# A change to a kernel

A Trainium2 kernel in Tile for eight cores. Each change is traced through the code before it is run; then its result is given, and at the end why.

## The inputs

From the reference program:

~~~python
kernel_name = 'mk_adj_resnorm_d2_adj_512_f27567'
~~~

The reference program's inputs, by name, type and shape, before any split over the cores:

~~~text
x: bfloat16 [128, 128, 512]
adj: bfloat16 [128, 128, 128]
L0_gnn_W: bfloat16 [512, 1024]
L1_gnn_W1: bfloat16 [1024, 512]
L1_gnn_b1: bfloat16 [1024]
L1_gnn_gamma: bfloat16 [1024]
L1_gnn_beta: bfloat16 [1024]
L1_gnn_W2: bfloat16 [512, 1024]
L1_gnn_b2: bfloat16 [512]
~~~

## The kernel

This version passes the check below.

~~~python
import concourse.bass as bass
import concourse.tile as tile
from concourse import mybir
from concourse import replica_groups as rg
from concourse.libnrt import PhysicalAddress
from contextlib import ExitStack, nullcontext
BF = mybir.dt.bfloat16
F32 = mybir.dt.float32
ALU = mybir.AluOpType
ACTF = mybir.ActivationFunctionType
AX = mybir.AxisListType
ENG = mybir.EngineType
NB = 16
SIZES = (4, 4, 4, 2, 2)
STARTS = tuple(sum(SIZES[:g]) for g in range(len(SIZES)))
NG = len(SIZES)
BATCHES = ((0, 2), (2, 2), (4, 2), (6, 2), (8, 2), (10, 1), (11, 1), (12, 1), (13, 1), (14, 1), (15, 1))
IN_DRAM = 6
P = 128
F = 512
H = 1024
CORES = 8
def input_shard_spec():
    c = ("core_a", "core_b", "hbm")
    return {"x": (c, None, None), "adj": (c, None, None)}
def kernel(tc, ins, outs):
    nc = tc.nc
    x, adj = ins["x"], ins["adj"]
    W, W1, b1 = ins["L0_gnn_W"], ins["L1_gnn_W1"], ins["L1_gnn_b1"]
    gamma, beta = ins["L1_gnn_gamma"], ins["L1_gnn_beta"]
    W2, b2 = ins["L1_gnn_W2"], ins["L1_gnn_b2"]
    out = outs[0]
    pe, dve, act, pool, sp = nc.tensor, nc.vector, nc.scalar, nc.gpsimd, nc.sync
    recv = [nc.dram_tensor(f"recv{i}", [CORES, P, n, F], BF) for i, (_, n) in enumerate(BATCHES[:IN_DRAM])]
    with ExitStack() as es:
        const = es.enter_context(tc.sbuf_pool(name="const", bufs=1))
        work = es.enter_context(tc.sbuf_pool(name="work", bufs=2))
        small = es.enter_context(tc.sbuf_pool(name="small", bufs=4))
        psum = es.enter_context(tc.psum_pool(name="psum", bufs=2))
        def span(g):
            return slice(STARTS[g], STARTS[g] + SIZES[g])
        zero = const.tile([P, F], BF, name="zero")
        dve.memset(zero[:], 0.0)
        ident = const.tile([P, P], BF, name="ident")
        pool.memset(ident[:], 0.0)
        pool.affine_select(out=ident[:], in_=ident[:], compare_op=ALU.not_equal, fill=1.0, base=0, pattern=[[-1, P]], channel_multiplier=1)
        meanw = const.tile([P, 1], BF, name="meanw")
        dve.memset(meanw[:], 1.0 / H)
        ones = const.tile([P, 1], BF, name="ones")
        dve.memset(ones[:], 1.0)
        epsc = const.tile([P, 1], F32, name="epsc")
        dve.memset(epsc[:], 1e-5)
        act.activation(small.tile([P, 1], F32, name="rs")[:], epsc[:], ACTF.Sqrt)
        An = [const.tile([P, SIZES[g], P], BF, name=f"An{g}") for g in range(NG)]
        AT = [const.tile([P, SIZES[g], P], BF, name=f"AT{g}") for g in range(NG)]
        xn = [const.tile([P, SIZES[g], F], BF, name=f"xn{g}") for g in range(NG)]
        xT = [const.tile([P, 4, SIZES[g] * P], BF, name=f"xT{g}") for g in range(NG)]
        WT = const.tile([P, 2, 2, 4, 256], BF, name="WT")
        W1T = const.tile([P, 2, 4, F], BF, name="W1T")
        W2T = const.tile([P, 8, F], BF, name="W2T")
        W2c = W2T
        vec = const.tile([24, P], BF, name="vec")
        b2B = const.tile([P, F], BF, name="b2B")
        xr = x.rearrange("b n f -> (b n) f")
        ar = adj.rearrange("b i j -> (b i) j")
        def rows(g):
            return slice(STARTS[g] * P, (STARTS[g] + SIZES[g]) * P)
        def load_A(eng, g):
            eng.dma_start(out=An[g][:], in_=adj[span(g)].rearrange("b i j -> i b j"))
        def load_AT(g):
            sp.dma_start_transpose(out=AT[g][:].rearrange("j b i -> j (b i)"), in_=ar[rows(g), :])
        def load_x(eng, g):
            eng.dma_start(out=xn[g][:], in_=x[span(g)].rearrange("b n f -> n b f"))
        def load_xT(g):
            sp.dma_start_transpose(out=xT[g][:], in_=xr[rows(g), :])
        def load_W(ab, oh):
            sp.dma_start_transpose(out=WT[:, ab, oh], in_=W[oh * 256 : (oh + 1) * 256, ab * F : (ab + 1) * F])
        def load_xT0(half):
            cols = slice(half * 2 * P, (half + 1) * 2 * P)
            sp.dma_start_transpose(out=xT[0][:, :, cols], in_=xr[cols, :])
        load_xT0(0)
        load_W(0, 0)
        load_xT0(1)
        load_A(sp, 0)
        load_W(0, 1)
        load_x(sp, 0)
        load_W(1, 0)
        load_W(1, 1)
        load_AT(0)
        load_A(sp, 1)
        load_xT(1)
        load_x(sp, 1)
        load_AT(1)
        for i, v in enumerate((b1, gamma, beta)):
            sp.dma_start(out=vec[i * 8 : (i + 1) * 8, :], in_=v.rearrange("(k p) -> k p", p=P))
        sp.dma_start(out=b2B[:], in_=b2[:].unsqueeze(0).to_broadcast([P, F]))
        for i in range(2):
            sp.dma_start_transpose(out=W1T[:, i], in_=W1[i * F : (i + 1) * F, :])
        sp.dma_start_transpose(out=W2T[:], in_=W2[:, :])
        for g in range(2, NG):
            load_A(sp, g)
            load_AT(g)
            load_xT(g)
            load_x(sp, g)
        def mm(o, l, r, start, stop):
            pe.matmul(o, l, r, start=start, stop=stop, skip_group_check=True)
        def warm(n):
            for i in range(n):
                wp = psum.tile([P, F], F32, tag="z", name="wp")
                mm(wp[:], zero[:, 0:P], zero[:], True, True)
        def vectors():
            vp = psum.tile([P, 24], BF, tag="tr", name="vp")
            pe.transpose(vp[:], vec[:], ident[0:24, 0:24])
            b1f = const.tile([P, 8], F32, name="b1f")
            act.copy(b1f[:], vp[:, 0:8])
            gaf = const.tile([P, 8], F32, name="gaf")
            act.copy(gaf[:], vp[:, 8:16])
            gb = const.tile([P, 8, 2], BF, name="gb")
            act.mul(gb[:, :, 0], vp[:, 8:16], 1.0 / H)
            act.copy(gb[:, :, 1], vp[:, 16:24])
            act.mul(b2B[:], b2B[:], 0.5)
            return b1f, gaf, gb
        def weights2(done):
            cp = psum.tile([P, 4, 2], F32, tag="y", name="cp")
            for q in range(4):
                for k in range(8):
                    mm(cp[:, q, :], W2T[:, k, q * P : (q + 1) * P], gb[:, k, :], k == 0, k == 7)
            cols = const.tile([P, 4, 2], BF, name="cols")
            act.copy(cols[:], cp[:])
            w2g = work.tile([P, 2, F], F32, name="w2g", bufs=1)
            with tc.issue_after(last_relu[-1].ins):
                for k in (6, 7):
                    act.mul(w2g[:, k - 6, :], W2T[:, k, :], gaf[:, k : k + 1])
            yield
            mp = psum.tile([P, F], F32, tag="y", name="mp")
            for q in range(4):
                mm(mp[:, q * P : (q + 1) * P], cols[:, q, 0:1].to_broadcast([P, P]), ident[:], True, True)
            mpf = const.tile([P, F], F32, name="mpf")
            act.copy(mpf[:], mp[:])
            for k in range(8):
                if k >= 6:
                    pool.tensor_tensor(W2c[:, k, :], w2g[:, k - 6, :], mpf[:], ALU.subtract)
                else:
                    dve.scalar_tensor_tensor(W2c[:, k, :], W2T[:, k, :], gaf[:, k : k + 1], mp[:], ALU.mult, ALU.subtract)
            bp = psum.tile([P, F], F32, tag="y", name="bp")
            for q in range(4):
                mm(bp[:, q * P : (q + 1) * P], cols[:, q, 1:2].to_broadcast([P, P]), ident[:], True, True)
            b2g = const.tile([P, F], BF, name="b2g")
            act.copy(b2g[:], bp[:])
            done.append(b2g)
            yield
        def prep(g, ATn, PT):
            n = SIZES[g]
            early = g < 2
            eng = dve
            deg = small.tile([P, n], F32, name="deg")
            Hn = work.tile([P, n, P], BF, name="Hn")
            HT = work.tile([P, n, P], BF, name="HT")
            ddeg = work.tile([P, n, P], BF, name="ddeg", bufs=1)
            ddn = work.tile([P, n, P], BF, name="ddn")
            def diag_deg(sums):
                dve.tensor_scalar(deg[:], sums, 1e-6, None, ALU.max)
                dve.reciprocal(deg[:], deg[:])
                for b in range(n):
                    eng.tensor_scalar(ddeg[:, b, :], ident[:], deg[:, b : b + 1], None, ALU.mult)
            def scaled_A():
                ap = psum.tile([P, n, P], F32, tag="tr", name="ap")
                for b in range(n):
                    mm(ap[:, b, :], An[g][:, b, :], ddeg[:, b, :], True, True)
                ATn[g] = work.tile([P, n, P], BF, name="ATn")
                act.copy(ATn[g][:], ap[:])
            if early:
                dve.tensor_reduce(deg[:], An[g][:], AX.X, ALU.add)
                diag_deg(deg[:])
                yield
                scaled_A()
            behind = tc.issue_after(last[-1].ins) if g in (1, 2) else nullcontext()
            with behind:
                dve.tensor_scalar(Hn[:], An[g][:], 0.0, None, ALU.not_equal)
                dve.tensor_scalar(HT[:], AT[g][:], 0.0, None, ALU.not_equal)
            yield
            dp = psum.tile([P, 3, n], F32, tag="tr", name="dp")
            for b in range(n):
                if not early:
                    mm(dp[:, 0, b : b + 1], AT[g][:, b, :], ones[:], True, True)
                mm(dp[:, 1, b : b + 1], Hn[:, b, :], ones[:], True, True)
                mm(dp[:, 2, b : b + 1], HT[:, b, :], AT[g][:, b, 0:1], True, True)
            with tc.high_priority():
                if not early:
                    diag_deg(dp[:, 0, :])
                rbe = small.tile([P, n], F32, name="rbe")
                dve.tensor_scalar(rbe[:], dp[:, 1, :], 1.0, None, ALU.max)
                dve.reciprocal(rbe[:], rbe[:])
                rdn = small.tile([P, n], F32, name="rdn")
                dve.tensor_scalar(rdn[:], dp[:, 2, :], 1e-37, None, ALU.max)
                dve.reciprocal(rdn[:], rdn[:])
                dve.scalar_tensor_tensor(rdn[:], dp[:, 2, :], 0.0, rdn[:], ALU.is_gt, ALU.mult)
                for b in range(n):
                    eng.tensor_scalar(ddn[:, b, :], ident[:], rdn[:, b : b + 1], None, ALU.mult)
            yield
            if not early:
                scaled_A()
            hp = psum.tile([P, n, P], F32, tag="tr", name="hp")
            for b in range(n):
                mm(hp[:, b, :], Hn[:, b, :], ddn[:, b, :], True, True)
            HTD = work.tile([P, n, P], BF, name="HTD")
            for b in range(n):
                act.mul(HTD[:, b, :], hp[:, b, :], rbe[:, b : b + 1])
            yield
            gp = psum.tile([P, n, P], F32, tag="tr", name="gp")
            for b in range(n):
                mm(gp[:, b, :], HT[:, b, :], HTD[:, b, :], True, True)
            PT[g] = work.tile([P, n, P], BF, name="PT", bufs=3)
            act.copy(PT[g][:], gp[:])
            yield
        def layer_norm(dst, s):
            st = small.tile([P, 6], F32, name="st")
            dve.bn_stats(st[:], s)
            mv = small.tile([P, 2], F32, name="mv")
            dve.bn_aggr(mv[:], st[:])
            rs = small.tile([P, 1], F32, name="rs")
            act.activation(rs[:], mv[:, 1:2], ACTF.Sqrt, bias=epsc[:])
            dve.reciprocal(rs[:], rs[:])
            dve.tensor_scalar(dst, s, mv[:, 0:1], rs[:], ALU.subtract, ALU.mult)
        def agg(g, b, ATn):
            tp = psum.tile([P, 4, P], F32, tag="tr", name="tp")
            for k in range(4):
                mm(tp[:, k, :], xn[g][:, b, k * P : (k + 1) * P], ATn[:, b, :], True, True)
            aT = work.tile([P, 4, P], BF, name="aT", bufs=4)
            act.copy(aT[:], tp[:])
            return aT
        def dense0_x(g, b, op, oh):
            for k in range(4):
                mm(op[:].rearrange("n (h o) -> n h o", h=2)[:, oh], xT[g][:, k, b * P : (b + 1) * P], WT[:, 0, oh, k, :], k == 0 and oh.start == 0, False)
        def dense0_a(b, aT, op, oh):
            for k in range(4):
                mm(op[:].rearrange("n (h o) -> n h o", h=2)[:, oh], aT[:, k, :], WT[:, 1, oh, k, :], False, k == 3)
        def finish0(g, b, op, x1, x1h):
            s = work.tile([P, F], BF, name="s")
            last.append(dve.scalar_tensor_tensor(s[:], op[:], 0.0, xn[g][:, b, :], ALU.max, ALU.add))
            layer_norm(x1[:, b, :], s[:])
            pool.tensor_tensor(x1h[:, b, :], x1[:, b, :], b2B[:], ALU.add)
        whole = slice(0, 2)
        last_relu = []
        last = []
        def project(b, x1, PT, pxT):
            tp = psum.tile([P, 4, P], F32, tag="tr", name="tp")
            for k in range(4):
                mm(tp[:, k, :], x1[:, b, k * P : (k + 1) * P], PT[:, b, :], True, True)
            act.copy(pxT[:, :, b, :], tp[:])
        def hidden(h, n, pxT, rT, ts):
            qT = ts[1]
            zp = psum.tile([P, n * P], F32, tag="z", name="zp")
            for k in range(4):
                mm(zp[:], W1T[:, h // 4, k, h % 4 * P : (h % 4 + 1) * P], pxT[:, k].rearrange("d b n -> d (b n)"), k == 0, k == 3)
            last_relu.append(act.activation(rT[:, h, :], zp[:], ACTF.Relu, bias=b1f[:, h : h + 1]))
            adder = pool if n == 4 else dve
            if h % 2:
                act.square(qT[:, h, :], rT[:, h, :])
            else:
                dve.tensor_tensor(qT[:, h, :], rT[:, h, :], rT[:, h, :], ALU.mult)
            if h % 2:
                adder.tensor_tensor(ts[0][:, h // 2, :], rT[:, h - 1, :], rT[:, h, :], ALU.add)
                dve.tensor_tensor(qT[:, h // 2, :], qT[:, h - 1, :], qT[:, h, :], ALU.add)
            if h % 4 == 3:
                for t, eng in zip(ts, (adder, dve)):
                    eng.tensor_tensor(t[:, h // 2, :], t[:, h // 2, :], t[:, h // 2 - 1, :], ALU.add)
            if h == 7:
                for t, eng in zip(ts, (adder, dve)):
                    eng.tensor_tensor(t[:, 0, :], t[:, 1, :], t[:, 3, :], ALU.add)
        def stats_mm(g, ts):
            n = SIZES[g]
            sq = psum.tile([P, 2, n], F32, tag="tr", name="sq")
            for i in range(2):
                for b in range(n):
                    mm(sq[:, i, b : b + 1], ts[i][:, 0, b * P : (b + 1) * P], meanw[:], True, True)
            m2 = small.tile([P, n], F32, name="m2")
            act.square(m2[:], sq[:, 0, :])
            var = small.tile([P, n], F32, name="var")
            dve.tensor_tensor(var[:], sq[:, 1, :], m2[:], ALU.subtract)
            dve.tensor_scalar(var[:], var[:], 0.0, None, ALU.max)
            rs = small.tile([P, n], F32, name="rs2")
            act.activation(rs[:], var[:], ACTF.Sqrt, bias=epsc[:])
            dve.reciprocal(rs[:], rs[:])
            return rs
        def second(b, rT, mid):
            yp = psum.tile([P, F], F32, tag="y", name="yp")
            for h in range(8):
                mm(yp[:], rT[:, h, b * P : (b + 1) * P], W2c[:, h, :], h == 0, h == 7)
                if h + 1 in mid:
                    mid[h + 1]()
            return yp
        def scale2(b, yp, rs):
            t = work.tile([P, F], BF, name="t")
            dve.scalar_tensor_tensor(t[:], yp[:], rs[:, b : b + 1], b2g[:], ALU.mult, ALU.add)
            return t
        def finish2(b, t, PT, x1h, o):
            fp = psum.tile([P, F], F32, tag="o", name="fp")
            mm(fp[:], PT[:, b, :], t[:], True, True)
            s = work.tile([P, F], BF, name="s2")
            dve.scalar_tensor_tensor(s[:], x1h[:, b, :], 2.0, fp[:], ALU.mult, ALU.add)
            layer_norm(o, s[:])
        land = [const.tile([P, CORES - 1, n, F], BF, name=f"land{i}") for i, (_, n) in enumerate(BATCHES[IN_DRAM:])]
        places = [t[:] for t in recv + land]
        with tc.collective(replica_groups=[list(range(CORES))], shared_outs=places, sems=len(BATCHES)) as cc:
            def phys(arm, r):
                return PhysicalAddress.from_phys(
                    rg.logical_to_physical_core_id(arm.logical - arm.logical % CORES + r, arm.node_id_4), node_id=arm.node_id_4
                )
            def exchange(i, o):
                first, count = BATCHES[i]
                if i < IN_DRAM:
                    buf = recv[i][1:].rearrange("r p k f -> p r k f")
                else:
                    buf = land[i - IN_DRAM][:]
                for arm in tc.SwitchCoreId([ENG.Pool, ENG.SP]):
                    r = arm.logical % CORES
                    root = phys(arm, 0)
                    if r:
                        cc.remote_dma(
                            recv[i][r] if i < IN_DRAM else buf[:, r - 1],
                            o[:],
                            remote_sem=cc.sems[i],
                            pid=root.pnc,
                            routing_id=root.rid,
                            dma_engine_mask=rg.get_dma_mask_from_physical(arm.pa.phys, root.phys),
                        )
                        continue
                    n = sum(
                        bin(rg.get_dma_mask_from_physical(phys(arm, q).phys, root.phys)).count("1") for q in range(1, CORES)
                    )
                    acquired = recv[i][1:] if i < IN_DRAM else buf
                    cc.wait_entry_barrier(synchronizes=[acquired])
                    sp.dma_start(out=out[first : first + count].rearrange("k p f -> p k f"), in_=o[:])
                    cc.wait_inc(cc.sems[i], n, acquire=[acquired])
                    rest = out.rearrange("(r i) p f -> r i p f", i=NB)[1:, first : first + count]
                    for k in range(count):
                        sp.dma_start(out=rest[:, k].rearrange("r p f -> p r f"), in_=buf[:, :, k])
            x1, x1h, ATn, PT, pxT, rT, rs, ts = ({} for _ in range(8))
            def begin0(g):
                n = SIZES[g]
                x1[g] = work.tile([P, n, F], BF, name="x1")
                x1h[g] = work.tile([P, n, F], BF, name="x1h", bufs=3)
                pxT[g] = work.tile([P, 4, n, P], BF, name="pxT")
            aTs = {}
            def ahead(g, b):
                if b == 0:
                    begin0(g)
                aTs[g, b] = agg(g, b, ATn[g])
            def L0(graphs, nxt, fill):
                for (g, b), n in zip(graphs, graphs[1:] + [nxt]):
                    op = psum.tile([P, F], F32, tag="o", name="op")
                    dense0_x(g, b, op, whole)
                    if n:
                        ahead(*n)
                    fill()
                    dense0_a(b, aTs.pop((g, b)), op, whole)
                    finish0(g, b, op, x1[g], x1h[g])
                    fill()
            def first_L0(ready, fill):
                begin0(0)
                n = SIZES[0]
                op = [psum.tile([P, F], F32, tag="oy"[b // 2], name=f"op{b}") for b in range(n)]
                for b in range(n):
                    dense0_x(0, b, op[b], slice(0, 1))
                for b in range(n):
                    dense0_x(0, b, op[b], slice(1, 2))
                    if b == 1:
                        ready()
                aT = [agg(0, 0, ATn[0]), agg(0, 1, ATn[0])]
                for h in range(2):
                    for b in range(2):
                        dense0_a(b, aT[b], op[b], slice(h, h + 1))
                        if h:
                            finish0(0, b, op[b], x1[0], x1h[0])
                            aT.append(agg(0, b + 2, ATn[0]))
                            fill()
                for b in range(2, n):
                    dense0_a(b, aT[b], op[b], whole)
                    finish0(0, b, op[b], x1[0], x1h[0])
                    fill()
            def HID(g, at):
                n = SIZES[g]
                rT[g] = work.tile([P, 8, n * P], BF, name="rT")
                qT = work.tile([P, 8, n * P], BF, name="qT", bufs=1)
                ts[g] = [work.tile([P, 4, n * P], BF, name="tr", bufs=1), qT]
                for h in range(8):
                    hidden(h, n, pxT[g], rT[g], ts[g])
                    if h in at:
                        at[h]()
            def norm(g):
                def f():
                    rs[g] = stats_mm(g, ts[g])
                return f
            os_, leave = {}, []
            def send():
                for f in leave:
                    f()
                leave.clear()
            pend = []
            def close():
                if not pend:
                    return
                g, b, t = pend.pop()
                i = STARTS[g] + b
                (batch,) = [k for k, (f, n) in enumerate(BATCHES) if f <= i < f + n]
                first, count = BATCHES[batch]
                if i == first:
                    os_[batch] = work.tile([P, count, F], BF, name=f"o{count}", bufs=4 if count == 1 else 2)
                finish2(b, t, PT[g], x1h[g], os_[batch][:, i - first, :])
                if i == first + count - 1:
                    leave.append(lambda: exchange(batch, os_[batch]))
            def Y(g, b, mid={}, after=lambda: None):
                yp = second(b, rT[g], mid)
                if g not in rs:
                    norm(g)()
                with tc.high_priority():
                    t = scale2(b, yp, rs[g])
                after()
                close()
                pend.append((g, b, t))
            def pairs(g, sl=slice(0, None)):
                return [(g, b) for b in range(SIZES[g])][sl]
            def proj(g, b):
                return lambda: project(b, x1[g], PT[g], pxT[g])
            preps = [prep(g, ATn, PT) for g in range(NG)]
            def step(*gs):
                def f():
                    for g in gs:
                        next(preps[g], None)
                return f
            with tc.manual_schedule(engines={ENG.PE, ENG.Pool}):
                def run(*fs):
                    def f():
                        for h in fs:
                            h()
                    return f
                def turns(*fs):
                    it = iter(fs)
                    return lambda: next(it, lambda: None)()
                vecs = []
                nothing = lambda: None
                def run(*fs):
                    def f():
                        for h in fs:
                            h()
                    return f
                def turns(*fs):
                    it = iter(fs)
                    return lambda: next(it, lambda: None)()
                got, b2s = [], []
                nothing = lambda: None
                step(0)()
                warm(9)
                first_L0(
                    step(0),
                    turns(run(step(0), step(1)), step(1), nothing, run(step(0), lambda: ahead(1, 0))),
                )
                got = []
                L0(
                    pairs(1, slice(0, 3)),
                    (1, 3),
                    turns(
                        step(0, 1),
                        lambda: got.append(vectors()),
                        proj(0, 0),
                        proj(0, 1),
                        proj(0, 2),
                        proj(0, 3),
                    ),
                )
                b1f, gaf, gb = got[0]
                w2 = weights2(b2s)
                HID(0, {0: step(1), 1: step(2), 2: lambda: next(w2), 3: step(1, 2), 5: lambda: next(w2), 6: step(2)})
                (b2g,) = b2s
                L0([(1, 3), (2, 0)], (2, 1), turns(nothing, step(2)))
                Y(0, 0, after=proj(1, 0))
                Y(0, 1, after=proj(1, 1))
                Y(0, 2, after=run(proj(1, 2), proj(1, 3)))
                Y(0, 3, after=send)
                HID(1, {0: close, 2: send})
                L0(pairs(2, slice(1, 4)), None, turns(nothing, step(3, 4), nothing, step(3, 4)))
                norm(1)()
                Y(1, 0, after=proj(2, 0))
                Y(1, 1, after=run(proj(2, 1), step(3)))
                Y(1, 2, after=run(proj(2, 2), proj(2, 3)))
                Y(1, 3, after=send)
                HID(2, {0: close, 1: step(4), 2: send, 4: step(3), 6: lambda: ahead(3, 0)})
                L0(pairs(3), None, turns(nothing, step(4)))
                Y(2, 0, {5: proj(3, 0)})
                Y(2, 1, {5: proj(3, 1)})
                HID(3, {0: close, 3: send, 6: lambda: ahead(4, 0)})
                L0(pairs(4), None, nothing)
                norm(3)()
                Y(2, 2, {5: proj(4, 0)})
                Y(2, 3, {5: proj(4, 1)}, send)
                HID(4, {0: run(close, send)})
                Y(3, 0)
                Y(3, 1)
                send()
                norm(4)()
                Y(4, 0, {6: close})
                send()
                Y(4, 1, {6: close})
                send()
                close()
                send()
~~~

## The check

Each version is built for the chip and then run in the instruction-level simulator with its race detector on. The run must end, and the outputs must be finite and agree with the reference within bounds. A version can fail by a data race, a semaphore race, a deadlock, NaN or inf, wrong values, a read of memory that it has not written, or a refusal by the build. The simulator fills memory that was never written with NaN and refuses most reads of bytes that still belong to an earlier tile. Tile gives a tile its slot at its first write; tiles of one tag take their slots in the order in which the code first writes them, while other ready work may be reordered; a deadlock over slots is found when the kernel is built. The race detector takes semaphore waits and drains, with what follows from them, as order. Queue order serves between TensorE's matmuls and transposes, except in the row-tile case below; on another engine it does not order a compute instruction's write after an earlier compute instruction's read, whatever the distance. It also counts as data races, when nothing orders them, two engines on one PSUM bank and 32-partition quadrant, reads included; two matmuls from different row tiles of one tiling mode into one bank and quadrant; and two Pool instructions in which different Q7 cores both read or both write the same 16 partitions, the cores being counted from each operand's start partition. A wait on an engine's compute instruction covers its earlier compute instructions. Most reads of SBUF or PSUM bytes last written under another tensor's name are refused, padding included.

## Change 1, to the kernel above

~~~diff
--- before.py
+++ after.py
@@ -86,6 +86,7 @@
         load_x(sp, 0)
         load_W(1, 0)
         load_W(1, 1)
+        sp.dma_start(out=b2B[:], in_=b2[:].unsqueeze(0).to_broadcast([P, F]))
         load_AT(0)
         load_A(sp, 1)
         load_xT(1)
@@ -93,7 +94,6 @@
         load_AT(1)
         for i, v in enumerate((b1, gamma, beta)):
             sp.dma_start(out=vec[i * 8 : (i + 1) * 8, :], in_=v.rearrange("(k p) -> k p", p=P))
-        sp.dma_start(out=b2B[:], in_=b2[:].unsqueeze(0).to_broadcast([P, F]))
         for i in range(2):
             sp.dma_start_transpose(out=W1T[:, i], in_=W1[i * F : (i + 1) * F, :])
         sp.dma_start_transpose(out=W2T[:], in_=W2[:, :])
@@ -118,7 +118,6 @@
             gb = const.tile([P, 8, 2], BF, name="gb")
             act.mul(gb[:, :, 0], vp[:, 8:16], 1.0 / H)
             act.copy(gb[:, :, 1], vp[:, 16:24])
-            act.mul(b2B[:], b2B[:], 0.5)
             return b1f, gaf, gb
         def weights2(done):
             cp = psum.tile([P, 4, 2], F32, tag="y", name="cp")
@@ -200,6 +199,7 @@
             yield
             if not early:
                 scaled_A()
+                yield
             hp = psum.tile([P, n, P], F32, tag="tr", name="hp")
             for b in range(n):
                 mm(hp[:, b, :], Hn[:, b, :], ddn[:, b, :], True, True)
@@ -213,15 +213,16 @@
             PT[g] = work.tile([P, n, P], BF, name="PT", bufs=3)
             act.copy(PT[g][:], gp[:])
             yield
-        def layer_norm(dst, s):
-            st = small.tile([P, 6], F32, name="st")
-            dve.bn_stats(st[:], s)
-            mv = small.tile([P, 2], F32, name="mv")
-            dve.bn_aggr(mv[:], st[:])
+        def layer_norm(dst, s, total):
+            neg = small.tile([P, 1], F32, name="neg")
+            dve.tensor_scalar(neg[:], total[:], -1.0 / F, None, ALU.mult)
+            sq = work.tile([P, F], BF, name="sq", bufs=1)
+            ssq = small.tile([P, 1], F32, name="ssq")
+            act.activation(sq[:], s, ACTF.Square, bias=neg[:], accum_out=ssq[:])
             rs = small.tile([P, 1], F32, name="rs")
-            act.activation(rs[:], mv[:, 1:2], ACTF.Sqrt, bias=epsc[:])
+            act.activation(rs[:], ssq[:], ACTF.Sqrt, bias=epsc[:], scale=1.0 / F)
             dve.reciprocal(rs[:], rs[:])
-            dve.tensor_scalar(dst, s, mv[:, 0:1], rs[:], ALU.subtract, ALU.mult)
+            dve.tensor_scalar(dst, s, neg[:], rs[:], ALU.add, ALU.mult)
         def agg(g, b, ATn):
             tp = psum.tile([P, 4, P], F32, tag="tr", name="tp")
             for k in range(4):
@@ -237,8 +238,12 @@
                 mm(op[:].rearrange("n (h o) -> n h o", h=2)[:, oh], aT[:, k, :], WT[:, 1, oh, k, :], False, k == 3)
         def finish0(g, b, op, x1, x1h):
             s = work.tile([P, F], BF, name="s")
-            last.append(dve.scalar_tensor_tensor(s[:], op[:], 0.0, xn[g][:, b, :], ALU.max, ALU.add))
-            layer_norm(x1[:, b, :], s[:])
+            total = small.tile([P, 1], F32, name="total")
+            last.append(dve.scalar_tensor_tensor(s[:], op[:], 0.0, xn[g][:, b, :], ALU.max, ALU.add, accum_out=total[:]))
+            layer_norm(x1[:, b, :], s[:], total)
+            if g == 0 and b == 0:
+                with tc.issue_after(last[-1].ins):
+                    dve.tensor_scalar(b2B[:], b2B[:], 0.5, None, ALU.mult)
             pool.tensor_tensor(x1h[:, b, :], x1[:, b, :], b2B[:], ALU.add)
         whole = slice(0, 2)
         last_relu = []
@@ -248,6 +253,8 @@
             for k in range(4):
                 mm(tp[:, k, :], x1[:, b, k * P : (k + 1) * P], PT[:, b, :], True, True)
             act.copy(pxT[:, :, b, :], tp[:])
+        def parts(n):
+            return 8 if n == 4 else 6
         def hidden(h, n, pxT, rT, ts):
             qT = ts[1]
             zp = psum.tile([P, n * P], F32, tag="z", name="zp")
@@ -255,33 +262,38 @@
                 mm(zp[:], W1T[:, h // 4, k, h % 4 * P : (h % 4 + 1) * P], pxT[:, k].rearrange("d b n -> d (b n)"), k == 0, k == 3)
             last_relu.append(act.activation(rT[:, h, :], zp[:], ACTF.Relu, bias=b1f[:, h : h + 1]))
             adder = pool if n == 4 else dve
-            if h % 2:
+            if h % 4 == 1:
                 act.square(qT[:, h, :], rT[:, h, :])
             else:
                 dve.tensor_tensor(qT[:, h, :], rT[:, h, :], rT[:, h, :], ALU.mult)
-            if h % 2:
+            if h % 2 and h < parts(n):
                 adder.tensor_tensor(ts[0][:, h // 2, :], rT[:, h - 1, :], rT[:, h, :], ALU.add)
                 dve.tensor_tensor(qT[:, h // 2, :], qT[:, h - 1, :], qT[:, h, :], ALU.add)
-            if h % 4 == 3:
+            if h % 4 == 3 and h < parts(n):
                 for t, eng in zip(ts, (adder, dve)):
                     eng.tensor_tensor(t[:, h // 2, :], t[:, h // 2, :], t[:, h // 2 - 1, :], ALU.add)
-            if h == 7:
+            if h == parts(n) - 1:
                 for t, eng in zip(ts, (adder, dve)):
-                    eng.tensor_tensor(t[:, 0, :], t[:, 1, :], t[:, 3, :], ALU.add)
-        def stats_mm(g, ts):
+                    eng.tensor_tensor(t[:, 0, :], t[:, 1, :], t[:, h // 2, :], ALU.add)
+        def stats_mm(g, ts, rT):
             n = SIZES[g]
             sq = psum.tile([P, 2, n], F32, tag="tr", name="sq")
             for i in range(2):
+                full = (rT, ts[1])[i]
+                blocks = [ts[i][:, 0, :]] + [full[:, h, :] for h in range(parts(n), 8)]
                 for b in range(n):
-                    mm(sq[:, i, b : b + 1], ts[i][:, 0, b * P : (b + 1) * P], meanw[:], True, True)
-            m2 = small.tile([P, n], F32, name="m2")
-            act.square(m2[:], sq[:, 0, :])
-            var = small.tile([P, n], F32, name="var")
-            dve.tensor_tensor(var[:], sq[:, 1, :], m2[:], ALU.subtract)
-            dve.tensor_scalar(var[:], var[:], 0.0, None, ALU.max)
-            rs = small.tile([P, n], F32, name="rs2")
-            act.activation(rs[:], var[:], ACTF.Sqrt, bias=epsc[:])
-            dve.reciprocal(rs[:], rs[:])
+                    for k, t in enumerate(blocks):
+                        mm(sq[:, i, b : b + 1], t[:, b * P : (b + 1) * P], meanw[:], k == 0, k == len(blocks) - 1)
+            with tc.high_priority():
+                mean = small.tile([P, n], F32, name="mean")
+                dve.tensor_copy(mean[:], sq[:, 0, :])
+                var = small.tile([P, n], F32, name="var")
+                dve.tensor_tensor(var[:], mean[:], mean[:], ALU.mult)
+                dve.tensor_tensor(var[:], sq[:, 1, :], var[:], ALU.subtract)
+                dve.tensor_scalar(var[:], var[:], 0.0, None, ALU.max)
+                rs = small.tile([P, n], F32, name="rs2")
+                act.activation(rs[:], var[:], ACTF.Sqrt, bias=epsc[:])
+                dve.reciprocal(rs[:], rs[:])
             return rs
         def second(b, rT, mid):
             yp = psum.tile([P, F], F32, tag="y", name="yp")
@@ -298,8 +310,9 @@
             fp = psum.tile([P, F], F32, tag="o", name="fp")
             mm(fp[:], PT[:, b, :], t[:], True, True)
             s = work.tile([P, F], BF, name="s2")
-            dve.scalar_tensor_tensor(s[:], x1h[:, b, :], 2.0, fp[:], ALU.mult, ALU.add)
-            layer_norm(o, s[:])
+            total = small.tile([P, 1], F32, name="total")
+            dve.scalar_tensor_tensor(s[:], x1h[:, b, :], 2.0, fp[:], ALU.mult, ALU.add, accum_out=total[:])
+            layer_norm(o, s[:], total)
         land = [const.tile([P, CORES - 1, n, F], BF, name=f"land{i}") for i, (_, n) in enumerate(BATCHES[IN_DRAM:])]
         places = [t[:] for t in recv + land]
         with tc.collective(replica_groups=[list(range(CORES))], shared_outs=places, sems=len(BATCHES)) as cc:
@@ -390,7 +403,7 @@
                         at[h]()
             def norm(g):
                 def f():
-                    rs[g] = stats_mm(g, ts[g])
+                    rs[g] = stats_mm(g, ts[g], rT[g])
                 return f
             os_, leave = {}, []
             def send():
@@ -454,24 +467,35 @@
                 warm(9)
                 first_L0(
                     step(0),
-                    turns(run(step(0), step(1)), step(1), nothing, run(step(0), lambda: ahead(1, 0))),
+                    turns(run(step(0), step(1)), nothing, step(1), run(step(0), lambda: ahead(1, 0))),
                 )
                 got = []
                 L0(
                     pairs(1, slice(0, 3)),
-                    (1, 3),
+                    None,
                     turns(
-                        step(0, 1),
+                        step(0),
                         lambda: got.append(vectors()),
-                        proj(0, 0),
+                        run(proj(0, 0), step(1)),
                         proj(0, 1),
-                        proj(0, 2),
-                        proj(0, 3),
+                        run(proj(0, 2), proj(0, 3)),
                     ),
                 )
+                ahead(1, 3)
                 b1f, gaf, gb = got[0]
                 w2 = weights2(b2s)
-                HID(0, {0: step(1), 1: step(2), 2: lambda: next(w2), 3: step(1, 2), 5: lambda: next(w2), 6: step(2)})
+                HID(
+                    0,
+                    {
+                        0: run(step(1), step(2)),
+                        1: step(2),
+                        2: lambda: next(w2),
+                        3: step(1),
+                        4: step(2),
+                        5: lambda: next(w2),
+                        6: step(2),
+                    },
+                )
                 (b2g,) = b2s
                 L0([(1, 3), (2, 0)], (2, 1), turns(nothing, step(2)))
                 Y(0, 0, after=proj(1, 0))
@@ -479,26 +503,25 @@
                 Y(0, 2, after=run(proj(1, 2), proj(1, 3)))
                 Y(0, 3, after=send)
                 HID(1, {0: close, 2: send})
-                L0(pairs(2, slice(1, 4)), None, turns(nothing, step(3, 4), nothing, step(3, 4)))
+                L0(pairs(2, slice(1, 4)), None, turns(step(3), step(3, 4), step(4), step(3), step(4)))
                 norm(1)()
                 Y(1, 0, after=proj(2, 0))
                 Y(1, 1, after=run(proj(2, 1), step(3)))
                 Y(1, 2, after=run(proj(2, 2), proj(2, 3)))
                 Y(1, 3, after=send)
-                HID(2, {0: close, 1: step(4), 2: send, 4: step(3), 6: lambda: ahead(3, 0)})
-                L0(pairs(3), None, turns(nothing, step(4)))
-                Y(2, 0, {5: proj(3, 0)})
-                Y(2, 1, {5: proj(3, 1)})
+                HID(2, {0: close, 1: step(4), 2: send, 4: step(3), 5: step(4), 6: lambda: ahead(3, 0)})
+                L0(pairs(3), None, nothing)
+                Y(2, 0, {6: proj(3, 0)})
+                Y(2, 1, {6: proj(3, 1)})
                 HID(3, {0: close, 3: send, 6: lambda: ahead(4, 0)})
                 L0(pairs(4), None, nothing)
                 norm(3)()
                 Y(2, 2, {5: proj(4, 0)})
                 Y(2, 3, {5: proj(4, 1)}, send)
-                HID(4, {0: run(close, send)})
                 Y(3, 0)
-                Y(3, 1)
                 send()
-                norm(4)()
+                HID(4, {0: close, 2: send})
+                Y(3, 1, {4: norm(4)})
                 Y(4, 0, {6: close})
                 send()
                 Y(4, 1, {6: close})
~~~

### Trace

**Step 1. The hunks in order.**
- The `b2B` load moves up the SP queue. Its halving moves from `act.mul` in `vectors` to a DVE `tensor_scalar` in `finish0` for g=0, b=0.
- `prep` for late groups gains a `yield` after `scaled_A()`.
- `layer_norm` drops `bn_stats`/`bn_aggr` and takes `total`. New tags are `neg`, `ssq`, `total` (small) and `sq` (work, bufs=1).
- `finish0` and `finish2` add `accum_out=total[:]`.
- `hidden` gets `parts(n)`. `stats_mm` takes `rT`, sums several blocks, and does its square on DVE.
- The PE schedule changes: the `step` places, `ahead(1, 3)`, `HID(4)` after `Y(3, 0)`, and `norm(4)` inside `Y(3, 1)`.

**Step 2. Is `b2B` written before it is halved, and halved before it is read?** The DMA is in code ahead of everything in `finish0`. The first `finish0` call is (0,0); there the DVE halving precedes `pool.tensor_tensor(x1h..., b2B[:], ALU.add)`. Tile tracks DMA write, DVE write and Pool read. `last[-1]` was appended three lines earlier and is a DVE instruction, so the `issue_after` edge points backward and cannot form a cycle. Before the change, `act.mul` came after the g=0 adds in code, so those four graphs took b2 unhalved. Now every graph gets 2·(x1 + b2/2), which is the intended sum.

**Step 3. The layer norm arithmetic.** `neg = -total/512` is minus the mean. ACT computes Square(s + neg) and sums it into `ssq`. Then Sqrt(ssq/512 + 1e-5), a reciprocal, and `(s + neg) * rs`. That is the same function. `total` sums the results of relu(op) + xn or 2·x1h + fp; whether it sums before or after bf16 rounding matters only at rounding size. `neg` and `rs` are both F32, so they share a dtype, as the Trainium skill on the Vector engine demands of two pointer scalars. `ssq`, `total` and `neg` are F32, so no low-precision accumulation arises. DVE takes one PSUM tensor input in each form (`op` or `fp`). Whether the builder's `scalar_tensor_tensor` takes `accum_out` is not shown by the printed lines. The Trainium skill names Vector ops with an accumulator output and the ACTIVATE accumulator, so the operands look legal.

**Step 4. `sq` with one slot.** Nothing reads it, so each new write waits only on the previous ACT write. `small` tags have four slots and short lives. `rs2` is held per group: five tiles, and rs[4] needs rs[0], finished after Y(0,3).

**Step 5. Space.** The const tiles come to 107,232 bytes and work to 95,232 with `sq` at 1,024. Small is about 1,280 if a slot takes 32 bytes. The sum is 203,744 against about 212,992 usable, so it fits by some 9 KiB.

**Step 6. `hidden` by hand.** For n=4, parts is 8. h=1 gives t[0]=0+1; h=3 gives t[1]=2+3, then t[1]+=t[0]; h=5 gives t[2]; h=7 gives t[3], t[3]+=t[2], t[0]=t[1]+t[3] with `h // 2` = 3. All eight are in.
For n=2, parts is 6. At h=5, `t[:, h // 2]` is t[2]=4+5 and t[0]=t[1]+t[2], covering 0..5. The blocks h=6 and 7 are read raw: from `rT` for the sum, from `qT` for the squares. Pair sums touch qT[0..2] only, so qT[6] and qT[7] remain squares. ts[0][3] is unwritten but also unread. Each block enters exactly once.

**Step 7. Accumulation in the `sq` bank.** For n=2 each column gets three matmuls, start at k=0. A start clears the written-bits of the whole bank, but k is innermost, so each column is complete before the next start. No partial sum is lost. The DVE then reads `sq` with at most one PSUM input per instruction, and `var` in place under Tile's dependencies.

**Step 8. Generators.** Every prep now has five parts.
- Group 0: start, `ready` (ATn), fill 1, fill 4, then L0's first fill (PT[0]). proj(0,0) comes at fill 3.
- Group 1: fill 1, fill 3 (ATn[1]), then `ahead(1, 0)` at fill 4; part 3 at L0 fill 3, part 4 in HID(0) h=0, PT[1] at h=3. proj(1,0) comes later.
- Group 2: h=0, 1, 4 (ATn[2]), 6, then PT[2] in the next L0's second fill. `ahead(2, 0)` in that L0 finds ATn[2].
- Group 3: fills 1, 2, 4 (ATn[3]), then Y(1,1), HID(2) h=4 (PT[3]); `ahead(3, 0)` at h=6.
- Group 4: fills 2, 3, 5 (ATn[4]), HID(2) h=1, h=5 (PT[4]); `ahead(4, 0)` in HID(3).

`aTs[1, 3]` is made by `ahead(1, 3)` and popped by the next L0. No name is used before it is set.

**Step 9. Can the slots deadlock?** `ddeg` has one slot: ddeg[4] (fill 3) needs `scaled_A` of group 3 (fill 4), later in PE order. Does PE need ddeg[4] in between? Only `dense0_a(2,2)` lies there, which reads aT and WT. The bank `dp` of group 4 is freed by the `deg`, `rbe` and `rdn` readers, none of which reads ddeg. DVE is not under `manual_schedule`, so other ready work may go first. No cycle.
PT has three: PT[3] needs finish2(0,3), closed at HID(1) h=0; PT[4] needs finish2(1,3), closed at HID(2) h=0. Both are earlier. ATn[4] needs agg(2,3), issued in iteration two, before fill 5. Hn[3] and HT[3] reuse group 1's, Hn[4] and HT[4] group 2's, all consumed already. x1h[3] and x1h[4] need groups 0 and 1 closed, and they are.

**Step 10. The tail.** rT[4] takes rT[2]'s slot; `second(2, 3)` precedes HID(4). qT of group 4 needs norm(3), done before Y(2,2). Y(3,0) closes (2,3) and `send` ships it. HID(4) closes (3,0) at h=0 and ships at h=2. `norm(4)` writes a `tr` bank while yp's group is open in a `y` bank, so they do not clear each other's bits. Y(4,0) then finds rs[4]. (3,1), (4,0) and (4,1) close and ship in turn, so all eleven batches leave. Pool's order still has each send after its `finish2`.

**Step 11. Weighing.** No fault was met. The riskiest new access is `stats_mm` reading raw `qT` blocks 6 and 7, closed by `if h % 2 and h < parts(n)`. The residual doubt is the builder's handling of `accum_out` and unseen scheduling priorities. The forecast is a pass.

Verdict before the run: it passes the check (chance of passing: 83 in 100).

### Result

The version passed the check.

## Why change 1 passed

A near version read memory that it had not written, or went out of bounds:

~~~text
concourse.bass_interp.WorkerFailure: Worker process crashed during simulation: 2 (exit code 1), 3 (exit code 1), 4 (exit code 1), 5 (exit code 1), 6 (exit code 1), 7 (exit code 1)
Worker 2 raised RuntimeError: Attempt to read data for sbuf tensor tr_4657 (id: 298) accessed memory that's potentially conflicting with
- tr_3657 (line 399, id: 257)
(The other workers' errors are in this exception's `raised`, and on stderr.)
~~~

From that version to this one:

~~~diff
--- before.py
+++ after.py
@@ -270,5 +270,5 @@
                 adder.tensor_tensor(ts[0][:, h // 2, :], rT[:, h - 1, :], rT[:, h, :], ALU.add)
                 dve.tensor_tensor(qT[:, h // 2, :], qT[:, h - 1, :], qT[:, h, :], ALU.add)
-            if h % 4 == 3:
+            if h % 4 == 3 and h < parts(n):
                 for t, eng in zip(ts, (adder, dve)):
                     eng.tensor_tensor(t[:, h // 2, :], t[:, h // 2, :], t[:, h // 2 - 1, :], ALU.add)
~~~

Every group with `n == 2` has `parts(n)` equal to 6. At h=7 the line `if h % 2 and h < parts(n):` therefore skips the pair sum, and nothing writes `ts[0][:, 3, :]`. That block lies in the one-slot SBUF tag `tr`, so its bytes still belong to an earlier tile.

The easiest break is the next reduction. The line `if h % 4 == 3 and h < parts(n):` keeps it from running at h=7. At h=3 it still runs, on blocks 1 and 0, which are both written.

The near version has only `if h % 4 == 3:`. At h=7 it then adds `t[:, 3, :]` and `t[:, 2, :]` and so reads the unwritten block of `ts[0]`. Its message names one `tr` SBUF tile conflicting with another. These are likely the first n=2 tile and the n=4 tile before it; the message does not give the groups. The deciding rule is the check's: it refuses most reads of bytes that still belong to an earlier tile, and the near version's add at h=7 is such a read.

The stray sum would reach no output. `ts[0][:, 0, :]` is formed at h=5, and `stats_mm` reads `rT` and `qT` blocks 6 and 7 raw. In `qT`, block 3 is a written square, so only `ts[0]` faults. That a chip would still give right values is not run.

The trace in hindsight. The forecast was right. Step 6 decided it: "ts[0][3] is unwritten but also unread". It did not quote the second guard, which makes that true.

Step 11 is false: "closed by `if h % 2 and h < parts(n)`". Pair sums write `h // 2`, at most 3, so blocks 6 and 7 survive without that line. The access at risk was `ts[0][:, 3, :]`.

Step 2's "those four graphs took b2 unhalved" undercounts: `finish0` for (1, 0) also precedes `vectors()` in the second fill, so five did. Step 1's list of new tags leaves out `mean` in `small`, though step 5's 1,280 bytes (ten tags of four 32-byte slots) do count it.

The space sums, the five parts of each `prep` and the slot orders recount correctly. The pass settles the doubt over `accum_out` and that over unseen scheduling priorities, in the build and simulator only.

To carry over. When a guard shortens one stage of a reduction tree for some tile shapes, check that no later stage reads a block whose write was skipped, since a skipped write can leave the block holding an earlier tile's bytes.
